# A change to a kernel

A Trainium2 kernel in raw Bass. Each change is traced through the code before it is run; then its result is given, and at the end why.

## The inputs

From the reference program:

~~~python
kernel_name = 'mk_decoder_postln_d1_seqx_r4_70ca60'
~~~

The reference program's inputs, by name, type and shape:

~~~text
x: float32 [64, 256, 256]
ctx_1024: float32 [64, 77, 256]
L0_attn_Wq: float32 [256, 256]
L0_attn_bq: float32 [256]
L0_attn_Wk: float32 [256, 256]
L0_attn_bk: float32 [256]
L0_attn_Wv: float32 [256, 256]
L0_attn_bv: float32 [256]
L0_attn_Wp: float32 [256, 256]
L0_attn_bp: float32 [256]
L0_ffn_weight: float32 [256, 256]
~~~

## The kernel

This version passes the check below. Parts that the changes do not touch are left out, as marked.

~~~python
from contextlib import ExitStack
import concourse.bass as bass
from concourse import mybir
F32 = mybir.dt.float32
F32R = mybir.dt.float32r
BF16 = mybir.dt.bfloat16
ALU = mybir.AluOpType
ACT = mybir.ActivationFunctionType
AX = mybir.AxisListType
P = 128
HEADS = 16
DH = 16
QUADS = 4
PB = 2
SLOTS = 24
HW = 32
NPARTS = 6
KROWS = NPARTS * DH
LEAD = 9.5
EPS = 1e-5
LEVELS = 5
MASK_LOW, MASK_HIGH = 1, 26
KEY_EXP = [i * (MASK_HIGH - MASK_LOW) - 50 for i in range(LEVELS)]
QUERY_EXP = [MASK_HIGH - KEY_EXP[0]] + [MASK_LOW - e for e in KEY_EXP[:-1]]
def decoder_layer(nc, x, ctx_in, wq, bq, wk, bk, wv, bv, wp, bp, wf, out):
    B, S, E = x.shape
    C = ctx_in.shape[1]
    NP = B // PB
    T = S // P
    KT = PB * T
    EC = E // P
    TOK = PB * S
    CP = 80
    SCALE = float(DH) ** -0.5
    assert (T, EC, KT, TOK, HEADS * DH) == (2, 2, 4, 512, E) and 6 * QUADS == SLOTS and NP >= 5
    x_tiles = x.rearrange("b (t p) d -> p (b t) d", p=P)
    out_tiles = out.rearrange("b (t p) d -> p (b t) d", p=P)
    ctx_rows = ctx_in.rearrange("b k d -> k b d")
    with ExitStack() as ctx:
        def sb(name, shape, dt=F32):
            return ctx.enter_context(nc.sbuf_tensor(name, shape, dt))
        def bank(name):
            return ctx.enter_context(nc.psum_tensor(name, [P, 512], F32))
        class Signal:
            def __init__(self, name, per, step=1):
                self.sem = ctx.enter_context(nc.semaphore(name))
                self.per, self.step = per, step
            def value(self, pair, k):
                return pair * (self.per * self.step) + k * self.step
        def need(eng, signal, pair, k):
            v = signal.value(pair, k)
            if isinstance(v, int) and v <= 0:
                return
            eng.wait_ge(signal.sem, v)
        def need_apart(eng, signal, pair, k):
            v = signal.value(pair, k)
            if isinstance(v, int):
                return need(eng, signal, pair, k)
            v = eng.to_reg(v)
            eng.wait_ge(cst, CONSTANTS)
            eng.wait_ge(signal.sem, v)
        ps_av, ps_head = bank("ps_av"), bank("ps_head")
        ps_tail, ps_max, ps_st = ([bank(f"{n}{i}") for i in range(2)] for n in ("ps_tail", "ps_max", "ps_st"))
        ident = sb("ident", [P, P])
# ... lines 65 to 69 left out
        ones = sb("ones", [P, P])
        zeros = sb("zeros", [P, PB * T * 4])
        w_raw = sb("w_raw", [P, 5, EC, E])
        wT_hi = [sb(f"wT_hi{i}", [P, EC, E], F32R) for i in range(4)]
        wT_lo = [sb(f"wT_lo{i}", [P, EC, E], F32R) for i in range(4)]
        wfT = sb("wfT", [P, EC, E], F32R)
        bqk = sb("bqk", [P, 2, EC])
        bv_col = sb("bv_col", [P, EC])
        bv_bc = sb("bv_bc", [P, EC, P])
        bp_row = sb("bp_row", [1, E])
        bias_bc = sb("bias_bc", [P, E])
        wf_abs = sb("wf_abs", [P, 1])
        fscale = sb("fscale", [P, 1])
        wf_half = sb("wf_half", [P, 2])
        xt = sb("xt", [P, KT, E])
# ... lines 85 to 94 left out
        xres = sb("xres", [P, KT, E])
        ctx_sb = sb("ctx_sb", [C, PB, E])
        ctxT = sb("ctxT", [P, PB * EC, CP])
        BLOCKS = TOK // HW
# ... lines 99 to 120 left out
        wp_rows = h2[:, 0:EC, :]
        wf_q, wf_n = h1[:, 0:EC, :], h1[:, EC:2 * EC, :]
        W_IN = 16 * 16
        w_in = Signal("w_in", 1, W_IN)
        x_in = Signal("x_in", 1, 16)
        xres_in = Signal("xres_in", 1, 16)
# ... lines 127 to 130 left out
        mm_xT, mm_qk, mm_v = Signal("mm_xT", 2), Signal("mm_qk", 4), Signal("mm_v", 2)
# ... lines 132 to 144 left out
        z_ok, norm_ok, stats_ok = ([Signal(f"{n}{i}", 2) for i in range(3)] for n in ("z_ok", "norm_ok", "stats_ok"))
# ... lines 146 to 152 left out
        cst = ctx.enter_context(nc.semaphore("cst"))
        CONSTANTS = 12 + 2 * LEVELS + KT
        mask_in = ctx.enter_context(nc.semaphore("mask_in"))
        vcst = ctx.enter_context(nc.semaphore("vcst"))
        prep_mm = ctx.enter_context(nc.semaphore("prep_mm"))
        prep_hi = ctx.enter_context(nc.semaphore("prep_hi"))
        prep_lo = ctx.enter_context(nc.semaphore("prep_lo"))
        wp_ok = ctx.enter_context(nc.semaphore("wp_ok"))
        block = ctx.enter_context(nc.Block())
        def run(eng, iteration):
            iteration(-1, load=True, head=True)
            iteration(0, load=True, head=True, main=True)
            iteration(1, load=True, head=True, main=True, tail=True)
            iteration(2, load=True, head=True, main=True, tail=True, late=True)
            with eng.Fori(3, NP - 2) as p:
                iteration(p, load=True, head=True, main=True, tail=True, late=True)
            iteration(NP - 2, head=True, main=True, tail=True, late=True)
            iteration(NP - 1, main=True, tail=True, late=True)
            iteration(NP, tail=True, late=True)
            iteration(NP + 1, late=True)
        STEPS = [s / 4 for s in range(4 * SLOTS)]
        MAIN_SLOTS = STEPS[::4]
        def max_unit(p, t, main, head):
            if (t + LEAD) % 1:
                return None
            n = int(t + LEAD)
            if n < SLOTS:
                return (p, n) if main else None
            return (p + 1, n - SLOTS) if head else None
        MT_SLOT = {21.75: 0, 27.5: 1, 33.5: 2, 39: 3}
        MT_READ_SLOT = {20.75: 0, 27: 1, 34.75: 2, 38.5: 3}
        MROW_SLOT = {19.75: 0, 26.75: 1, 32: 2, 43: 3}
        AV_SLOT = {7.5: (0, 0), 7.75: (0, 1), 12: (1, 0), 13: (1, 1), 16.5: (2, 0), 19.75: (2, 1),
                   23.25: (3, 0), 24: (3, 1)}
        Y_SLOT = {8: 0, 14.25: 1, 21.25: 2, 23: 3}
        DIV_SLOT = {13.25: 0, 14.75: 1, 21.75: 2, 23.75: 3}
        YNT_SLOT = {17.5: 0, 24.25: 1}
        YNT_HI_SLOT = {21.25: 0, 27.5: 1}
        YNT_LO_SLOT = {24: 0, 27: 1}
        STACK_SLOT = {5.5: (0, 0), 8.25: (0, 1), 9.75: (1, 1), 11: (1, 0), 19.5: (2, 0), 22: (2, 1),
                      23.25: (3, 0), 27.25: (3, 1)}
        X_SLOT = {2.5: 0}
        RES_SLOT = {2.25: 0}
        BIAS_SLOT = {3.5: 0}
        XT_SLOT = {1.5: 0, 3.5: 1}
        XT_HI_SLOT = {1.75: 0, 2.5: 1}
        XT_LO_SLOT = {1.75: 0, 2.5: 1}
        QK_SLOT = {5: (0, 0), 6.5: (0, 1), 11.25: (1, 0), 14.25: (1, 1)}
        QK_HI_SLOT = {4.75: (0, 0), 5.25: (0, 1), 11: (1, 0), 14.75: (1, 1)}
        QK_REST_SLOT = {5.25: (0, 0), 7: (0, 1), 12.25: (1, 0), 16.25: (1, 1)}
        QK_MID_SLOT = {5: (0, 0), 7.5: (0, 1), 16.25: (1, 0), 19.75: (1, 1)}
        QK_COPY_SLOT = {5: (0, 0), 8.25: (0, 1), 11.25: (1, 0), 19.75: (1, 1)}
        QK_LOW_SLOT = {5.75: (0, 0), 7.75: (0, 1), 17.5: (1, 0), 20.75: (1, 1)}
        V_SLOT = {23: 0, 24.25: 1}
        V_READ_SLOT = {23.25: 0, 24.5: 1}
        PROJ_SLOT = {8: 0, 10.25: 1}
        PROJ_READ_SLOT = {9.5: 0, 10.5: 1}
        CTXT_SLOT = {11.5: 0}
        CTXT_READ_SLOT = {12.5: 0}
        STATS_SLOT = {10.75: (0, 0), 11.25: (0, 1), 21.5: (1, 0), 22: (1, 1), 30.25: (2, 0), 31.5: (2, 1)}
        AGGR_SLOT = {11.25: 0, 22: 1, 33.25: 2}
        POW_SLOT = {11.5: 0, 23.5: 1, 34.75: 2}
        NORM_SLOT = {13: (0, 0), 13.75: (0, 1), 24.25: (1, 0), 24.75: (1, 1), 35: (2, 0), 46.5: (2, 1)}
        H1T_SLOT = {15: 0, 16: 1}
        H1T_READ_SLOT = {15: 0, 15.75: 1}
        SCORE_SLOT = {17.5: 0}
        SCORE_MAX_SLOT = {18: 0}
        SOFTMAX_SLOT = {18: 0}
        PT_SLOT = {20.75: 0}
        PT_READ_SLOT = {19.5: 0}
        RSUM_SLOT = {20.5: 0}
        XAV_SLOT = {21.5: 0, 21.75: 1}
        XAV_READ_SLOT = {21.5: 0, 22: 1}
# ... lines 226 to 228 left out
        FFN_SLOT = {28.25: 0, 29.25: 1}
        FFN_READ_SLOT = {28.25: 0, 29.5: 1}
        STORE_SLOT = {36.25: 0, 44.75: 1}
        def heads_at(p, t, main, head):
            return [(p, t + SLOTS)] * main + [(p + 1, t)] * head
        def attention_at(p, t, tail, main):
            return [(p - 1, t + SLOTS)] * tail + [(p, t)] * main
        def tails_at(p, t, tail, late):
            return [(p - 2, t + SLOTS)] * late + [(p - 1, t)] * tail
        HI, HI_COPIES = (0, 2), (slice(1, 3), slice(3, 5))
        MID, MIDS, LOW = (3, 0), (slice(3, 6, 2), slice(0, 6, 5)), (4, 1)
        @block.sync
        def _(sp):
            sp.dma_start(xt[:, :, :], x_tiles[:, 0:KT, :]).then_inc(x_in.sem, 16)
            for i, w in enumerate((wq, wk, wv, wp, wf)):
                sp.dma_start(w_raw[:, i], w.rearrange("(c p) e -> p c e", p=P)).then_inc(w_in.sem, 16)
            with nc.allow_non_contiguous_dma(reason="biases by partition"):
                for i, b in enumerate((bq, bk)):
                    sp.dma_start(bqk[:, i, :], b.rearrange("(c p) -> p c", p=P)).then_inc(w_in.sem, 16)
                bv_rows = bv.rearrange("(c r j d) -> r j d c", r=2, j=4, d=DH)
                for j in range(4):
                    for r in range(2):
                        at = HW * j + DH * r
                        sp.dma_start(bv_col[at:at + DH, :], bv_rows[r, j]).then_inc(w_in.sem, 16)
            sp.dma_start(bp_row[:, :], bp.rearrange("(a e) -> a e", a=1)).then_inc(w_in.sem, 16)
            sp.wait_ge(cst, CONSTANTS)
            for i, first in enumerate((KROWS + 2, KROWS)):
                sp.dma_start(stack[i][first:P, :, :].rearrange("p h (t c) -> p (h t) c", c=P),
                             mask_rows[i][first:P, :].unsqueeze(1).to_broadcast([P - first, HEADS * KT, P]))\
                    .then_inc(mask_in, 16)
            def copy_stack(q, i, pair):
                c = q // 2
# ... lines 261 to 271 left out
            def iteration(p, load=False, head=False, main=False, tail=False, late=False):
                for t in STEPS:
                    if t in X_SLOT and load:
                        need_apart(sp, mm_xT, p + 1, 2)
                        sp.dma_start(xt[:, :, :], x_tiles[:, bass.ds((p + 2) * KT, KT), :])\
                            .then_inc(x_in.sem, 16)
                    for pair, a in tails_at(p, t, tail, late):
                        if a in RES_SLOT:
                            need_apart(sp, z_ok[0], pair - 1, 2)
                            sp.dma_start(xres[:, :, :], x_tiles[:, bass.ds(pair * KT, KT), :])\
                                .then_inc(xres_in.sem, 16)
                            need_apart(sp, mm_xav, pair - 1, 2)
                            sp.dma_start(ctx_sb[:, :, :], ctx_rows[:, bass.ds(pair * PB, PB), :])\
                                .then_inc(ctx_landed.sem, 16)
                    for pair, a in heads_at(p, t, main, head):
                        if a in MROW_SLOT:
                            q = MROW_SLOT[a]
                            need_apart(sp, mT_ok, pair, q + 1)
                            sp.dma_start(stack[0][KROWS:KROWS + 2, 4 * q:4 * q + 4, :], negmax_t[:, :])\
                                .then_inc(mrow_in[q].sem, 16)
                        if a in STACK_SLOT:
                            copy_stack(*STACK_SLOT[a], pair)
                    for pair, a in tails_at(p, t, tail, late):
                        if a in STORE_SLOT:
                            b = STORE_SLOT[a]
                            need_apart(sp, norm_ok[2], pair, 1 + b)
                            sp.dma_start(out_tiles[:, bass.ds(pair * KT + T * b, T), :],
                                         o_sb[:, T * b:T * b + T, :]).then_inc(out_done[b].sem, 16)
            run(sp, iteration)
            for b in range(PB):
                sp.wait_ge(out_done[b].sem, 16 * NP)
        @block.gpsimd
        def _(pool):
            pool.memset(ident[:, :], 0.0).then_inc(cst, 1)
            pool.memset(ident_b[:, :], 0.0).then_inc(cst, 1)
            pool.memset(xmask[:, :, :], 0.0).then_inc(cst, 1)
# ... lines 308 to 341 left out
            def iteration(p, load=False, head=False, main=False, tail=False, late=False):
                for t in STEPS:
# ... lines 344 to 379 left out
                    for pair, a in attention_at(p, t, tail, main):
                        if a in DIV_SLOT:
# ... lines 382 to 384 left out
                            pool.tensor_tensor(out=y_div[:, q // 2, :, q % 2, :], in0=y_raw[:, q % 2, :, 0:DH],
                                               in1=rden[:, q % 2, :].unsqueeze(2).to_broadcast([P, BLOCKS, DH]),
                                               op=ALU.mult).then_inc(div_ok.sem, 1)
                        if a in YNT_LO_SLOT:
                            c = YNT_LO_SLOT[a]
                            need(pool, ynT_hi_ok, pair, c + 1)
                            pool.tensor_tensor(out=ynT_lo[:, c, :], in0=ynT[:, c, :], in1=ynT_hi[:, c, :].bitcast(F32),
                                               op=ALU.subtract).then_inc(ynT_lo_ok.sem, 1)
                    for pair, a in tails_at(p, t, tail, late):
                        if a in BIAS_SLOT:
                            need(pool, xres_in, pair, 1)
                            if isinstance(pair, int) and pair == 0:
                                pool.wait_ge(prep_lo, 5)
                            pool.tensor_tensor(out=xres[:, :, :], in0=xres[:, :, :],
                                               in1=bias_bc[:, :].unsqueeze(1).to_broadcast([P, KT, E]),
                                               op=ALU.add).then_inc(xres_ok.sem, 1)
                        if a in POW_SLOT:
                            ln = POW_SLOT[a]
# ... lines 403 to 406 left out
                            pool.tensor_tensor(out=shift[:, ln], in0=negmean[:, ln], in1=rstd[:, ln],
                                               op=ALU.mult).then_inc(shift_ok[ln].sem, 1)
            run(pool, iteration)
        @block.scalar
        def _(act):
            for i in range(5):
                act.wait_ge(prep_mm, i + 2)
                dst = wfT if i == 4 else wT_hi[i]
                act.activation(dst[:, :, :].rearrange("p c e -> p (c e)"), ps_tail[0][:, :] if i % 2 else ps_head[:, :],
                               ACT.Copy).then_inc(prep_hi, 1)
            def normalize(pair, ln, b):
                z = ln_tiles[ln]
                need(act, shift_ok[ln], pair, 1)
                for k in (T * b, T * b + 1):
                    last = act.activation(z[:, k, :], z[:, k, :], ACT.Identity, bias=shift[:, ln, k:k + 1],
                                          scale=rstd[:, ln, k:k + 1])
                last.then_inc(norm_ok[ln].sem, 1)
            def by_chunk(tile, b):
                return tile[:, :, b * S:(b + 1) * S]
            def banked(b):
                return ps_tail[b][:, :].rearrange("p (c s) -> p c s", s=S)
            def after_attention(pair, a):
                if a in NORM_SLOT:
                    normalize(pair, *NORM_SLOT[a])
                if a in CTXT_READ_SLOT:
                    need(act, mm_ctxT, pair, 1)
                    act.activation(ctxT[:, :, 0:C],
                                   ps_tail[0][:, 0:PB * EC * CP].rearrange("p (n c) -> p n c", c=CP)[:, :, 0:C],
                                   ACT.Copy).then_inc(ctxT_ok.sem, 1)
                if a in H1T_READ_SLOT:
                    b = H1T_READ_SLOT[a]
                    need(act, mm_h1T, pair, b + 1)
                    act.activation(by_chunk(h1T, b), banked(b), ACT.Copy).then_inc(h1T_ok.sem, 1)
                if a in SOFTMAX_SLOT:
                    need(act, nmx_ok, pair, 1)
                    need(act, rsum_ok, pair - 1, 1)
                    for k in range(KT):
                        last = act.activation(p2[:, k, :], sc[:, k, :], ACT.Exp, bias=nmx[:, k:k + 1],
                                              accum_out=ssum[:, k:k + 1])
                    last.then_inc(p2_ok.sem, 1)
                if a in PT_READ_SLOT:
                    need(act, mm_pT, pair, 1)
                    act.activation(p2T[:, :], ps_tail[1][0:C, :], ACT.Copy).then_inc(p2T_ok.sem, 1)
                if a in H2T_HI_SLOT:
                    b = H2T_HI_SLOT[a]
                    need(act, mm_h2T, pair, b + 1)
                    act.activation(by_chunk(h2T_hi, b), banked(b), ACT.Copy).then_inc(h2T_hi_ok.sem, 1)
            def prepare(pair, a):
# ... lines 455 to 465 left out
                if a in XT_HI_SLOT:
                    c = XT_HI_SLOT[a]
                    need(act, mm_xT, pair, c + 1)
                    act.activation(xT_hi[:, c, :], ps_head[:, :], ACT.Copy).then_inc(xT_hi_ok.sem, 1)
                if a in QK_HI_SLOT:
                    c, i = QK_HI_SLOT[a]
# ... lines 472 to 474 left out
                    act.activation(parts[i][:, c, HI[i], :], ps_head[:, :], ACT.Identity,
                                   bias=bqk[:, i, c:c + 1]).then_inc(qk_hi_ok.sem, 1)
                if a in V_READ_SLOT:
                    b = V_READ_SLOT[a]
                    need(act, mm_v, pair, b + 1)
                    need(act, mm_av, pair - 1, 7 + b)
                    act.activation(v_ext[:, T * b:T * b + T, :, 0:DH].rearrange("p t h d -> p (t h) d"),
                                   ps_head[:, :].rearrange("p (n d) -> p n d", d=DH),
                                   ACT.Copy).then_inc(v_ok.sem, 1)
            def iteration(p, load=False, head=False, main=False, tail=False, late=False):
                for t in STEPS:
                    if main and t in MAIN_SLOTS:
                        s = int(t)
                        q = s // 6
                        need(act, mm_st, p, s + 1)
                        need(act, mm_av, p, 2 * q - 2)
                        act.activation(probs[:, q % 2, s % 6, :], ps_st[s % 2][:, :], ACT.Exp,
                                       scale=SCALE).then_inc(exp_ok.sem, 1)
                    for pair, a in attention_at(p, t, tail, main):
                        if a in YNT_HI_SLOT:
                            c = YNT_HI_SLOT[a]
                            need(act, ynT_ok, pair, c + 1)
                            need(act, mm_proj, pair - 1, 2)
                            act.activation(ynT_hi[:, c, :], ynT[:, c, :], ACT.Copy).then_inc(ynT_hi_ok.sem, 1)
                    for pair, a in heads_at(p, t, main, head):
                        prepare(pair, a)
                    for pair, a in tails_at(p, t, tail, late):
                        after_attention(pair, a)
            run(act, iteration)
        @block.vector
        def _(dve):
            steps = [0]
            def step(ins):
                steps[0] += 1
                ins.then_inc(vcst, 1)
                dve.wait_ge(vcst, steps[0])
            dve.memset(v_ext[:, :, :, :], 0.0).then_inc(vcst, 1)
            dve.memset(negmax[:, :], 0.0).then_inc(vcst, 1)
            steps[0] = 2
            dve.wait_ge(vcst, 2)
            step(dve.memset(v_ext[:, :, :, DH:DH + 1], 1.0))
            dve.wait_ge(w_in.sem, W_IN)
            step(dve.tensor_reduce(wf_abs[:, :], w_raw[:, 4], axis=AX.XY, op=ALU.add,
                                   apply_absolute_value=True))
            dve.wait_ge(prep_mm, 1)
            step(dve.tensor_scalar(fscale[:, :], ps_av[:, 0:1], 1.0 / (E * E), EPS, ALU.mult, ALU.max))
            for i, half in enumerate((0.5, -0.5)):
                step(dve.tensor_scalar(wf_half[:, i:i + 1], fscale[:, :], half, None, ALU.mult))
            step(dve.tensor_scalar(wf_q, w_raw[:, 4], wf_half[:, 0:1], None, ALU.is_gt))
            step(dve.tensor_scalar(wf_n, w_raw[:, 4], wf_half[:, 1:2], None, ALU.is_lt))
            step(dve.tensor_tensor(out=wf_q, in0=wf_q, in1=wf_n, op=ALU.subtract))
            for c in range(EC):
                step(dve.tensor_scalar(bv_bc[:, c, :], ones[:, :], bv_col[:, c:c + 1], None, ALU.mult))
            for i in range(4):
                dve.wait_ge(prep_hi, i + 1)
                dve.tensor_tensor(out=wT_lo[i][:, :, :].rearrange("p c e -> p (c e)"),
                                  in0=ps_tail[0][:, :] if i % 2 else ps_head[:, :],
                                  in1=wT_hi[i][:, :, :].rearrange("p c e -> p (c e)").bitcast(F32),
                                  op=ALU.subtract).then_inc(prep_lo, 1)
            dve.wait_ge(prep_mm, 7)
            dve.tensor_copy(bias_bc[:, :], ps_av[:, 0:E]).then_inc(prep_lo, 1)
            def by_chunk(tile, b):
                return tile[:, :, b * S:(b + 1) * S]
            def banked(b):
                return ps_tail[b][:, :].rearrange("p (c s) -> p c s", s=S)
            def after_attention(pair, a):
                if a in H2T_LO_SLOT:
                    b = H2T_LO_SLOT[a]
                    need(dve, h2T_hi_ok, pair, b + 1)
                    dve.tensor_tensor(out=by_chunk(h2T_lo, b), in0=banked(b), in1=by_chunk(h2T_hi, b).bitcast(F32),
                                      op=ALU.subtract).then_inc(h2T_lo_ok.sem, 1)
                if a in FFN_READ_SLOT:
                    b = FFN_READ_SLOT[a]
                    need(dve, mm_ffn, pair, b + 1)
                    need(dve, out_done[b], pair - 1, 1)
                    for k in (T * b, T * b + 1):
                        last = dve.scalar_tensor_tensor(
                            out=o_sb[:, k, :], in0=ps_tail[b][:, (k % T) * E:(k % T + 1) * E],
                            scalar=fscale[:, 0:1], in1=h2[:, k, :], op0=ALU.mult, op1=ALU.add)
                    last.then_inc(z_ok[2].sem, 1)
                if a in PROJ_READ_SLOT:
                    b = PROJ_READ_SLOT[a]
                    need(dve, mm_proj, pair, b + 1)
                    need(dve, xres_ok, pair, 1)
                    dve.tensor_tensor(out=h1[:, T * b:T * b + T, :].rearrange("p t e -> p (t e)"),
                                      in0=ps_tail[b][:, :],
                                      in1=xres[:, T * b:T * b + T, :].rearrange("p t e -> p (t e)"),
                                      op=ALU.add).then_inc(z_ok[0].sem, 1)
                if a in SCORE_MAX_SLOT:
                    need(dve, mm_sc, pair, 1)
                    dve.tensor_tensor(out=sc[:, :, :],
                                      in0=ps_tail[0][:, 0:KT * CP].rearrange("p (k c) -> p k c", c=CP)[:, :, 0:C],
                                      in1=xmask[:, :, :], op=ALU.add).then_inc(sc_ok.sem, 1)
                    need(dve, sc_ok, pair, 1)
                    dve.tensor_reduce(nmx[:, :], sc[:, :, :], axis=AX.X, op=ALU.max, negate=True)\
                        .then_inc(nmx_ok.sem, 1)
                if a in RSUM_SLOT:
                    need(dve, p2_ok, pair, 1)
                    dve.reciprocal(rsum[:, :], ssum[:, :]).then_inc(rsum_ok.sem, 1)
                if a in XAV_READ_SLOT:
                    b = XAV_READ_SLOT[a]
                    need(dve, rsum_ok, pair, 1)
                    need(dve, mm_xav, pair, b + 1)
                    for k in (T * b, T * b + 1):
                        last = dve.scalar_tensor_tensor(
                            out=h2[:, k, :], in0=ps_tail[b][:, (k % T) * E:(k % T + 1) * E],
                            scalar=rsum[:, k:k + 1], in1=h1[:, k, :], op0=ALU.mult, op1=ALU.add)
                    last.then_inc(z_ok[1].sem, 1)
                if a in STATS_SLOT:
                    ln, b = STATS_SLOT[a]
                    need(dve, z_ok[ln], pair, 1 + b)
                    for k in (T * b, T * b + 1):
                        last = dve.bn_stats(bnst[:, ln, k, :], ln_tiles[ln][:, k, :])
                    last.then_inc(stats_ok[ln].sem, 1)
                if a in AGGR_SLOT:
                    ln = AGGR_SLOT[a]
                    need_apart(dve, stats_ok[ln], pair, 2)
                    for k in range(KT):
                        last = dve.bn_aggr(mv[:, ln, k, :], bnst[:, ln, k, :])
                    last.then_inc(mv_ok[ln].sem, 1)
                    need(dve, mv_ok[ln], pair, 1)
                    dve.tensor_scalar(vareps[:, ln], mv[:, ln, :, 1], EPS, None, ALU.add)
                    dve.tensor_scalar(negmean[:, ln], mv[:, ln, :, 0], -1.0, None, ALU.mult).then_inc(var_ok[ln].sem, 1)
            def prepare(pair, a):
                if a in XT_LO_SLOT:
                    c = XT_LO_SLOT[a]
                    need(dve, xT_hi_ok, pair, c + 1)
                    dve.tensor_tensor(out=xT_lo[:, c, :], in0=ps_head[:, :], in1=xT_hi[:, c, :].bitcast(F32),
                                      op=ALU.subtract).then_inc(xT_lo_ok.sem, 1)
                if a in QK_REST_SLOT:
                    c, i = QK_REST_SLOT[a]
# ... lines 606 to 611 left out
            def iteration(p, load=False, head=False, main=False, tail=False, late=False):
                for t in STEPS:
                    unit = max_unit(p, t, main, head)
                    if unit:
                        pair, n = unit
                        q, b, u = n // 6, n // 3 % 2, n % 3
                        need(dve, mm_max, pair, n + 1)
                        if n % 6 == 0:
                            need(dve, negmax_ok, pair, q - 1)
                        m = rowmax[:, q % 2, b]
                        out, cols = (m[:, 0, :], P) if u == 0 else (m[:, 1, 2 * u - 2:2 * u], S)
                        dve.tensor_reduce(out, ps_max[n % 2][:, :].rearrange("p (j c) -> p j c", c=cols),
                                          axis=AX.X, op=ALU.max, negate=True).then_inc(max_ok.sem, 1)
                    for pair, a in attention_at(p, t, tail, main):
                        if a in Y_SLOT:
                            q = Y_SLOT[a]
                            need(dve, mm_av, pair, 2 * q + 2)
                            need(dve, div_ok, pair, q - 1)
                            dve.transpose(y_raw[:, q % 2].rearrange("p k r -> p (k r)"), ps_av[:, :])\
                                .then_inc(y_ok.sem, 1)
                            need(dve, y_ok, pair, q + 1)
                            dve.reciprocal(rden[:, q % 2, :], y_raw[:, q % 2, :, DH]).then_inc(rden_ok.sem, 1)
                        if a in YNT_SLOT:
                            c = YNT_SLOT[a]
                            need(dve, div_ok, pair, 2 * c + 2)
                            need(dve, ynT_lo_ok, pair - 1, c + 1)
                            dve.transpose(ynT[:, c, :], y_div[:, c].rearrange("p k r d -> p (k r d)"))\
                                .then_inc(ynT_ok.sem, 1)
                    for pair, a in heads_at(p, t, main, head):
                        prepare(pair, a)
                    for pair, a in tails_at(p, t, tail, late):
                        after_attention(pair, a)
            run(dve, iteration)
        @block.tensor
        def _(pe):
            def three_passes(dst, st_hi, st_lo, mv_hi, mv_lo, chunks):
                n = 0
                for c in range(chunks):
                    for a, m in ((st_hi, mv_hi), (st_hi, mv_lo), (st_lo, mv_hi)):
                        last = pe.matmul(dst, a(c), m(c), start=(n == 0), stop=(n == 3 * chunks - 1))
                        n += 1
                return last
            pe.wait_ge(cst, 11)
            pe.wait_ge(vcst, 4)
            pe.matmul(ps_av[:, 0:1], ones[:, :], wf_abs[:, :], start=True, stop=True).then_inc(prep_mm, 1)
            pe.wait_ge(w_in.sem, W_IN)
            def transpose_weights(i, src):
                dst = ps_tail[0] if i % 2 else ps_head
                for ci in range(EC):
                    for co in range(EC):
                        last = pe.transpose(dst[:, ci * E + co * P:ci * E + co * P + P],
                                            src[:, co, ci * P:(ci + 1) * P], ident[:, :])
                last.then_inc(prep_mm, 1)
            for i in range(4):
                if i >= 2:
                    pe.wait_ge(prep_lo, i - 1)
                if i == 3:
                    pe.wait_ge(wp_ok, 2 * EC)
                transpose_weights(i, wp_rows if i == 3 else w_raw[:, i])
            pe.wait_ge(vcst, 12)
            pe.wait_ge(prep_lo, 4)
            transpose_weights(4, wf_q)
            n = 0
            for c in range(EC):
                for part in (wT_hi[3], wT_lo[3]):
                    pe.matmul(ps_av[:, 0:E], bv_bc[:, c, :], part[:, c, :].bitcast(F32), start=(n == 0), stop=False)
                    n += 1
            pe.matmul(ps_av[:, 0:E], ones[0:1, :], bp_row[:, :], start=False, stop=True).then_inc(prep_mm, 1)
            pe.wait_ge(prep_hi, 5)
            pe.wait_ge(prep_lo, 5)
            pe.wait_ge(mask_in, 32)
            def after_attention(pair, a):
# ... lines 684 to 699 left out
                if a in PROJ_SLOT:
                    b = PROJ_SLOT[a]
                    need(pe, ynT_lo_ok, pair, 2)
# ... lines 703 to 744 left out
            def transpose_batch(src, b):
                for c in range(EC):
                    for t in range(T):
                        last = pe.transpose(ps_tail[b][:, (c * T + t) * P:(c * T + t + 1) * P],
                                            src[:, T * b + t, c * P:(c + 1) * P], ident[:, :])
                return last
# ... lines 751 to 769 left out
            def prepare(pair, a):
# ... lines 771 to 776 left out
                if a in XT_SLOT:
                    c = XT_SLOT[a]
                    if c == 0:
                        need(pe, x_in, pair, 1)
# ... lines 781 to 783 left out
                    for k in range(KT):
                        last = pe.transpose(ps_head[:, k * P:(k + 1) * P], xt[:, k, c * P:(c + 1) * P], ident[:, :])
                    last.then_inc(mm_xT.sem, 1)
                if a in QK_SLOT:
                    c, i = QK_SLOT[a]
                    n = 2 * c + i + 1
                    if n == 1:
# ... lines 791 to 797 left out
                if a in V_SLOT:
# ... lines 799 to 809 left out
            def iteration(p, load=False, head=False, main=False, tail=False, late=False):
                for t in STEPS:
                    if main and t in MAIN_SLOTS:
                        s = int(t)
                        q, b, u = s // 6, s // 3 % 2, s % 3
                        if s % 6 == 0:
                            need(pe, mrow_in[q], p, 1)
                        need(pe, exp_ok, p, s - 1)
                        t0 = b * S
                        for j in (range(4) if u == 2 else range(2 * u, 2 * u + 2)):
                            h = 4 * q + j
                            if u == 2:
                                keys, queries, at = slice(t0 + P, t0 + S), slice(t0 + P, t0 + S), P * j
                            else:
                                keys, queries, at = slice(t0, t0 + P), slice(t0, t0 + S), S * (j % 2)
                            last = pe.matmul(ps_st[s % 2][:, at:at + queries.stop - queries.start],
                                             stack[1][0:KROWS + 2, h, keys], stack[0][0:KROWS + 2, h, queries],
                                             start=True, stop=True)
                        last.then_inc(mm_st.sem, 1)
                    unit = max_unit(p, t, main, head)
                    if unit:
                        pair, n = unit
                        q, b, u = n // 6, n // 3 % 2, n % 3
                        if n % 6 == 0:
                            for i in range(2):
                                need(pe, stack_in[q][i], pair, stack_in[q][i].per)
                        need(pe, max_ok, pair, n - 1)
                        t0 = b * S
                        first, second = slice(t0, t0 + P), slice(t0 + P, t0 + S)
                        for j in range(4):
                            if u == 0:
                                h, queries, keys, depth = 4 * q + j, first, first, P
                            else:
                                h, queries, keys, depth = (4 * q + 2 * u - 2 + j // 2, second,
                                                           *((first, KROWS), (second, P))[j % 2])
                            last = pe.matmul(ps_max[n % 2][:, P * j:P * j + P], stack[0][0:depth, h, queries],
                                             stack[1][0:depth, h, keys], start=True, stop=True)
                        last.then_inc(mm_max.sem, 1)
                    for pair, a in attention_at(p, t, tail, main):
                        if a in AV_SLOT:
                            attend(pair, *AV_SLOT[a])
                    for pair, a in heads_at(p, t, main, head):
                        prepare(pair, a)
                    for pair, a in tails_at(p, t, tail, late):
                        after_attention(pair, a)
            run(pe, iteration)
_INS = ["x", "ctx_1024", "L0_attn_Wq", "L0_attn_bq", "L0_attn_Wk", "L0_attn_bk", "L0_attn_Wv", "L0_attn_bv",
        "L0_attn_Wp", "L0_attn_bp", "L0_ffn_weight"]
def kernel(**inputs):
# ... lines 859 to 864 left out
    for name in _INS:
        a = _np.ascontiguousarray(inputs[name])
        arrays[f"in_{name}"] = a
        args.append(nc.dram_tensor(f"in_{name}", a.shape, _mybir.dt.from_np(a.dtype), kind="ExternalInput").ap())
    shape = inputs["x"].shape
    args.append(nc.dram_tensor("out_0", shape, _mybir.dt.float32, kind="ExternalOutput").ap())
# ... lines 871 to 874 left out
~~~

## The check

Each version is built for the chip and then run in the instruction-level simulator with its race detector on. The run must end, and the outputs must be finite and agree with the reference within bounds. A version can fail by a data race, a semaphore race, a deadlock, NaN or inf, wrong values, a read of memory that it has not written, or a refusal by the build. The simulator fills memory that was never written with NaN and refuses most reads of bytes that still belong to an earlier tile.

## Change 1, to the kernel above

~~~diff
--- before.py
+++ after.py
@@ -31,6 +31,7 @@
     EC = E // P
     TOK = PB * S
     CP = 80
+    XBUF = 3
     SCALE = float(DH) ** -0.5
     assert (T, EC, KT, TOK, HEADS * DH) == (2, 2, 4, 512, E) and 6 * QUADS == SLOTS and NP >= 5
     x_tiles = x.rearrange("b (t p) d -> p (b t) d", p=P)
@@ -81,7 +82,7 @@
         wf_abs = sb("wf_abs", [P, 1])
         fscale = sb("fscale", [P, 1])
         wf_half = sb("wf_half", [P, 2])
-        xt = sb("xt", [P, KT, E])
+        xt = sb("xt", [P, XBUF, KT, E])
         xT_hi = sb("xT_hi", [P, EC, TOK], F32R)
         xT_lo = sb("xT_lo", [P, EC, TOK], F32R)
         parts = [sb(f"parts{i}", [P, EC, NPARTS, TOK], BF16) for i in range(2)]
@@ -92,7 +93,6 @@
         negmax = sb("negmax", [P, P], BF16)
         negmax_t = sb("negmax_t", [2 * 4 * KT, P], BF16)
         probs = sb("probs", [P, 2, 6, 512])
-        xres = sb("xres", [P, KT, E])
         ctx_sb = sb("ctx_sb", [C, PB, E])
         ctxT = sb("ctxT", [P, PB * EC, CP])
         BLOCKS = TOK // HW
@@ -120,10 +120,10 @@
         ln_tiles = (h1, h2, o_sb)
         wp_rows = h2[:, 0:EC, :]
         wf_q, wf_n = h1[:, 0:EC, :], h1[:, EC:2 * EC, :]
-        W_IN = 16 * 16
+        WQK_IN, W_IN = 16 * 4, 16 * 12
+        wqk_in = Signal("wqk_in", 1, WQK_IN)
         w_in = Signal("w_in", 1, W_IN)
         x_in = Signal("x_in", 1, 16)
-        xres_in = Signal("xres_in", 1, 16)
         ctx_landed = Signal("ctx_landed", 1, 16)
         stack_in = [[Signal(f"{n}_stack_in{q}", 4 + (n == "q"), 16) for n in "qk"] for q in range(QUADS)]
         mrow_in = [Signal(f"mrow_in{q}", 1, 16) for q in range(QUADS)]
@@ -164,7 +164,7 @@
             iteration(0, load=True, head=True, main=True)
             iteration(1, load=True, head=True, main=True, tail=True)
             iteration(2, load=True, head=True, main=True, tail=True, late=True)
-            with eng.Fori(3, NP - 2) as p:
+            for p in range(3, NP - 2):
                 iteration(p, load=True, head=True, main=True, tail=True, late=True)
             iteration(NP - 2, head=True, main=True, tail=True, late=True)
             iteration(NP - 1, main=True, tail=True, late=True)
@@ -239,12 +239,14 @@
         MID, MIDS, LOW = (3, 0), (slice(3, 6, 2), slice(0, 6, 5)), (4, 1)
         @block.sync
         def _(sp):
-            sp.dma_start(xt[:, :, :], x_tiles[:, 0:KT, :]).then_inc(x_in.sem, 16)
-            for i, w in enumerate((wq, wk, wv, wp, wf)):
-                sp.dma_start(w_raw[:, i], w.rearrange("(c p) e -> p c e", p=P)).then_inc(w_in.sem, 16)
+            sp.dma_start(xt[:, 0, :, :], x_tiles[:, 0:KT, :]).then_inc(x_in.sem, 16)
+            for i, w in enumerate((wq, wk)):
+                sp.dma_start(w_raw[:, i], w.rearrange("(c p) e -> p c e", p=P)).then_inc(wqk_in.sem, 16)
             with nc.allow_non_contiguous_dma(reason="biases by partition"):
                 for i, b in enumerate((bq, bk)):
-                    sp.dma_start(bqk[:, i, :], b.rearrange("(c p) -> p c", p=P)).then_inc(w_in.sem, 16)
+                    sp.dma_start(bqk[:, i, :], b.rearrange("(c p) -> p c", p=P)).then_inc(wqk_in.sem, 16)
+                for i, w in enumerate((wv, wp, wf)):
+                    sp.dma_start(w_raw[:, 2 + i], w.rearrange("(c p) e -> p c e", p=P)).then_inc(w_in.sem, 16)
                 bv_rows = bv.rearrange("(c r j d) -> r j d c", r=2, j=4, d=DH)
                 for j in range(4):
                     for r in range(2):
@@ -272,14 +274,11 @@
             def iteration(p, load=False, head=False, main=False, tail=False, late=False):
                 for t in STEPS:
                     if t in X_SLOT and load:
-                        need_apart(sp, mm_xT, p + 1, 2)
-                        sp.dma_start(xt[:, :, :], x_tiles[:, bass.ds((p + 2) * KT, KT), :])\
+                        need_apart(sp, z_ok[0], p + 2 - XBUF, 2)
+                        sp.dma_start(xt[:, (p + 2) % XBUF, :, :], x_tiles[:, bass.ds((p + 2) * KT, KT), :])\
                             .then_inc(x_in.sem, 16)
                     for pair, a in tails_at(p, t, tail, late):
                         if a in RES_SLOT:
-                            need_apart(sp, z_ok[0], pair - 1, 2)
-                            sp.dma_start(xres[:, :, :], x_tiles[:, bass.ds(pair * KT, KT), :])\
-                                .then_inc(xres_in.sem, 16)
                             need_apart(sp, mm_xav, pair - 1, 2)
                             sp.dma_start(ctx_sb[:, :, :], ctx_rows[:, bass.ds(pair * PB, PB), :])\
                                 .then_inc(ctx_landed.sem, 16)
@@ -392,11 +391,11 @@
                                                op=ALU.subtract).then_inc(ynT_lo_ok.sem, 1)
                     for pair, a in tails_at(p, t, tail, late):
                         if a in BIAS_SLOT:
-                            need(pool, xres_in, pair, 1)
+                            need(pool, mm_xT, pair, 2)
                             if isinstance(pair, int) and pair == 0:
                                 pool.wait_ge(prep_lo, 5)
-                            pool.tensor_tensor(out=xres[:, :, :], in0=xres[:, :, :],
-                                               in1=bias_bc[:, :].unsqueeze(1).to_broadcast([P, KT, E]),
+                            xb = xt[:, pair % XBUF, :, :]
+                            pool.tensor_tensor(out=xb, in0=xb, in1=bias_bc[:, :].unsqueeze(1).to_broadcast([P, KT, E]),
                                                op=ALU.add).then_inc(xres_ok.sem, 1)
                         if a in POW_SLOT:
                             ln = POW_SLOT[a]
@@ -409,10 +408,10 @@
             run(pool, iteration)
         @block.scalar
         def _(act):
-            for i in range(5):
-                act.wait_ge(prep_mm, i + 2)
+            def weight_high(i):
+                act.wait_ge(prep_mm, i + 1 + (i >= 2))
                 dst = wfT if i == 4 else wT_hi[i]
-                act.activation(dst[:, :, :].rearrange("p c e -> p (c e)"), ps_tail[0][:, :] if i % 2 else ps_head[:, :],
+                act.activation(dst[:, :, :].rearrange("p c e -> p (c e)"), ps_tail[i % 2][:, :],
                                ACT.Copy).then_inc(prep_hi, 1)
             def normalize(pair, ln, b):
                 z = ln_tiles[ln]
@@ -463,10 +462,14 @@
                     need(act, rest_ok, pair, 2 * c + i + 1)
                     act.activation(parts[i][:, c, MIDS[i], :], rest[:, i:i + 1, :].to_broadcast([P, 2, TOK]),
                                    ACT.Copy).then_inc(mid_ok.sem, 1)
+                    if pair == 0 and (c, i) != (0, 0):
+                        weight_high(2 * c + i + 1)
                 if a in XT_HI_SLOT:
                     c = XT_HI_SLOT[a]
                     need(act, mm_xT, pair, c + 1)
                     act.activation(xT_hi[:, c, :], ps_head[:, :], ACT.Copy).then_inc(xT_hi_ok.sem, 1)
+                    if pair == 0:
+                        weight_high(c)
                 if a in QK_HI_SLOT:
                     c, i = QK_HI_SLOT[a]
                     need(act, mm_qk, pair, 2 * c + i + 1)
@@ -513,26 +516,24 @@
             steps[0] = 2
             dve.wait_ge(vcst, 2)
             step(dve.memset(v_ext[:, :, :, DH:DH + 1], 1.0))
-            dve.wait_ge(w_in.sem, W_IN)
-            step(dve.tensor_reduce(wf_abs[:, :], w_raw[:, 4], axis=AX.XY, op=ALU.add,
-                                   apply_absolute_value=True))
-            dve.wait_ge(prep_mm, 1)
-            step(dve.tensor_scalar(fscale[:, :], ps_av[:, 0:1], 1.0 / (E * E), EPS, ALU.mult, ALU.max))
-            for i, half in enumerate((0.5, -0.5)):
-                step(dve.tensor_scalar(wf_half[:, i:i + 1], fscale[:, :], half, None, ALU.mult))
-            step(dve.tensor_scalar(wf_q, w_raw[:, 4], wf_half[:, 0:1], None, ALU.is_gt))
-            step(dve.tensor_scalar(wf_n, w_raw[:, 4], wf_half[:, 1:2], None, ALU.is_lt))
-            step(dve.tensor_tensor(out=wf_q, in0=wf_q, in1=wf_n, op=ALU.subtract))
-            for c in range(EC):
-                step(dve.tensor_scalar(bv_bc[:, c, :], ones[:, :], bv_col[:, c:c + 1], None, ALU.mult))
-            for i in range(4):
+            def weight_low(i):
                 dve.wait_ge(prep_hi, i + 1)
-                dve.tensor_tensor(out=wT_lo[i][:, :, :].rearrange("p c e -> p (c e)"),
-                                  in0=ps_tail[0][:, :] if i % 2 else ps_head[:, :],
+                dve.tensor_tensor(out=wT_lo[i][:, :, :].rearrange("p c e -> p (c e)"), in0=ps_tail[i % 2][:, :],
                                   in1=wT_hi[i][:, :, :].rearrange("p c e -> p (c e)").bitcast(F32),
                                   op=ALU.subtract).then_inc(prep_lo, 1)
-            dve.wait_ge(prep_mm, 7)
-            dve.tensor_copy(bias_bc[:, :], ps_av[:, 0:E]).then_inc(prep_lo, 1)
+            def ternary_weights():
+                dve.wait_ge(w_in.sem, W_IN)
+                step(dve.tensor_reduce(wf_abs[:, :], w_raw[:, 4], axis=AX.XY, op=ALU.add,
+                                       apply_absolute_value=True))
+                dve.wait_ge(prep_mm, 3)
+                step(dve.tensor_scalar(fscale[:, :], ps_av[:, 0:1], 1.0 / (E * E), EPS, ALU.mult, ALU.max))
+                for i, half in enumerate((0.5, -0.5)):
+                    step(dve.tensor_scalar(wf_half[:, i:i + 1], fscale[:, :], half, None, ALU.mult))
+                step(dve.tensor_scalar(wf_q, w_raw[:, 4], wf_half[:, 0:1], None, ALU.is_gt))
+                step(dve.tensor_scalar(wf_n, w_raw[:, 4], wf_half[:, 1:2], None, ALU.is_lt))
+                step(dve.tensor_tensor(out=wf_q, in0=wf_q, in1=wf_n, op=ALU.subtract))
+                for c in range(EC):
+                    step(dve.tensor_scalar(bv_bc[:, c, :], ones[:, :], bv_col[:, c:c + 1], None, ALU.mult))
             def by_chunk(tile, b):
                 return tile[:, :, b * S:(b + 1) * S]
             def banked(b):
@@ -558,7 +559,7 @@
                     need(dve, xres_ok, pair, 1)
                     dve.tensor_tensor(out=h1[:, T * b:T * b + T, :].rearrange("p t e -> p (t e)"),
                                       in0=ps_tail[b][:, :],
-                                      in1=xres[:, T * b:T * b + T, :].rearrange("p t e -> p (t e)"),
+                                      in1=xt[:, pair % XBUF, T * b:T * b + T, :].rearrange("p t e -> p (t e)"),
                                       op=ALU.add).then_inc(z_ok[0].sem, 1)
                 if a in SCORE_MAX_SLOT:
                     need(dve, mm_sc, pair, 1)
@@ -601,6 +602,8 @@
                     need(dve, xT_hi_ok, pair, c + 1)
                     dve.tensor_tensor(out=xT_lo[:, c, :], in0=ps_head[:, :], in1=xT_hi[:, c, :].bitcast(F32),
                                       op=ALU.subtract).then_inc(xT_lo_ok.sem, 1)
+                    if pair == 0:
+                        weight_low(c)
                 if a in QK_REST_SLOT:
                     c, i = QK_REST_SLOT[a]
                     n = 2 * c + i + 1
@@ -609,6 +612,11 @@
                     dve.scalar_tensor_tensor(out=rest[:, i, :], in0=ps_head[:, :], scalar=bqk[:, i, c:c + 1],
                                              in1=parts[i][:, c, HI[i], :], op0=ALU.add, op1=ALU.subtract)\
                         .then_inc(rest_ok.sem, 1)
+                    if pair == 0:
+                        if n == 2:
+                            ternary_weights()
+                        elif n > 2:
+                            weight_low(n - 1)
             def iteration(p, load=False, head=False, main=False, tail=False, late=False):
                 for t in STEPS:
                     unit = max_unit(p, t, main, head)
@@ -629,6 +637,9 @@
                             need(dve, div_ok, pair, q - 1)
                             dve.transpose(y_raw[:, q % 2].rearrange("p k r -> p (k r)"), ps_av[:, :])\
                                 .then_inc(y_ok.sem, 1)
+                            if pair == 0 and q == 0:
+                                dve.wait_ge(prep_mm, 7)
+                                dve.tensor_copy(bias_bc[:, :], ps_tail[1][:, 0:E]).then_inc(prep_lo, 1)
                             need(dve, y_ok, pair, q + 1)
                             dve.reciprocal(rden[:, q % 2, :], y_raw[:, q % 2, :, DH]).then_inc(rden_ok.sem, 1)
                         if a in YNT_SLOT:
@@ -652,34 +663,41 @@
                         n += 1
                 return last
             pe.wait_ge(cst, 11)
-            pe.wait_ge(vcst, 4)
-            pe.matmul(ps_av[:, 0:1], ones[:, :], wf_abs[:, :], start=True, stop=True).then_inc(prep_mm, 1)
-            pe.wait_ge(w_in.sem, W_IN)
             def transpose_weights(i, src):
-                dst = ps_tail[0] if i % 2 else ps_head
                 for ci in range(EC):
                     for co in range(EC):
-                        last = pe.transpose(dst[:, ci * E + co * P:ci * E + co * P + P],
+                        last = pe.transpose(ps_tail[i % 2][:, ci * E + co * P:ci * E + co * P + P],
                                             src[:, co, ci * P:(ci + 1) * P], ident[:, :])
                 last.then_inc(prep_mm, 1)
-            for i in range(4):
-                if i >= 2:
-                    pe.wait_ge(prep_lo, i - 1)
-                if i == 3:
+            def first_xT(c):
+                if c == 0:
+                    pe.wait_ge(wqk_in.sem, WQK_IN)
+                    transpose_weights(0, w_raw[:, 0])
+                    transpose_weights(1, w_raw[:, 1])
+            def first_qk(n):
+                if n == 2:
+                    pe.wait_ge(vcst, 4)
+                    pe.matmul(ps_av[:, 0:1], ones[:, :], wf_abs[:, :], start=True, stop=True).then_inc(prep_mm, 1)
+                    pe.wait_ge(w_in.sem, W_IN)
+                    pe.wait_ge(prep_lo, 1)
+                    transpose_weights(2, w_raw[:, 2])
+                elif n == 3:
+                    pe.wait_ge(prep_lo, 2)
                     pe.wait_ge(wp_ok, 2 * EC)
-                transpose_weights(i, wp_rows if i == 3 else w_raw[:, i])
-            pe.wait_ge(vcst, 12)
-            pe.wait_ge(prep_lo, 4)
-            transpose_weights(4, wf_q)
-            n = 0
-            for c in range(EC):
-                for part in (wT_hi[3], wT_lo[3]):
-                    pe.matmul(ps_av[:, 0:E], bv_bc[:, c, :], part[:, c, :].bitcast(F32), start=(n == 0), stop=False)
-                    n += 1
-            pe.matmul(ps_av[:, 0:E], ones[0:1, :], bp_row[:, :], start=False, stop=True).then_inc(prep_mm, 1)
-            pe.wait_ge(prep_hi, 5)
-            pe.wait_ge(prep_lo, 5)
-            pe.wait_ge(mask_in, 32)
+                    transpose_weights(3, wp_rows)
+                elif n == 4:
+                    pe.wait_ge(vcst, 12)
+                    pe.wait_ge(prep_lo, 3)
+                    transpose_weights(4, wf_q)
+            def bias_row():
+                pe.wait_ge(prep_lo, 4)
+                n = 0
+                for c in range(EC):
+                    for part in (wT_hi[3], wT_lo[3]):
+                        pe.matmul(ps_tail[1][:, 0:E], bv_bc[:, c, :], part[:, c, :].bitcast(F32),
+                                  start=(n == 0), stop=False)
+                        n += 1
+                pe.matmul(ps_tail[1][:, 0:E], ones[0:1, :], bp_row[:, :], start=False, stop=True).then_inc(prep_mm, 1)
             def after_attention(pair, a):
                 if a in H2T_SLOT:
                     b = H2T_SLOT[a]
@@ -699,6 +717,9 @@
                     last.then_inc(mm_ffn.sem, 1)
                 if a in PROJ_SLOT:
                     b = PROJ_SLOT[a]
+                    if pair == 0 and b == 0:
+                        pe.wait_ge(prep_hi, 5)
+                        pe.wait_ge(prep_lo, 5)
                     need(pe, ynT_lo_ok, pair, 2)
                     need(pe, z_ok[2], pair - 1, b + 1)
                     for t in range(T):
@@ -782,11 +803,15 @@
                     else:
                         need(pe, xT_lo_ok, pair, 1)
                     for k in range(KT):
-                        last = pe.transpose(ps_head[:, k * P:(k + 1) * P], xt[:, k, c * P:(c + 1) * P], ident[:, :])
+                        last = pe.transpose(ps_head[:, k * P:(k + 1) * P], xt[:, pair % XBUF, k, c * P:(c + 1) * P], ident[:, :])
                     last.then_inc(mm_xT.sem, 1)
+                    if pair == 0:
+                        first_xT(c)
                 if a in QK_SLOT:
                     c, i = QK_SLOT[a]
                     n = 2 * c + i + 1
+                    if pair == 0 and n <= 2:
+                        pe.wait_ge(prep_lo, n)
                     if n == 1:
                         need(pe, xT_lo_ok, pair, 2)
                     else:
@@ -795,6 +820,8 @@
                     three_passes(ps_head[:, :],
                                  lambda k: wT_hi[i][:, k, out_c], lambda k: wT_lo[i][:, k, out_c],
                                  lambda k: xT_hi[:, k, :], lambda k: xT_lo[:, k, :], EC).then_inc(mm_qk.sem, 1)
+                    if pair == 0:
+                        first_qk(n)
                 if a in V_SLOT:
                     b = V_SLOT[a]
                     if b == 0:
@@ -807,6 +834,8 @@
                                             lambda c: xT_hi[:, c, tok], lambda c: xT_lo[:, c, tok],
                                             lambda c: wT_hi[2][:, c, :], lambda c: wT_lo[2][:, c, :], EC)
                     last.then_inc(mm_v.sem, 1)
+                    if pair == 0 and b == 1:
+                        bias_row()
             def iteration(p, load=False, head=False, main=False, tail=False, late=False):
                 for t in STEPS:
                     if main and t in MAIN_SLOTS:
@@ -830,6 +859,8 @@
                     if unit:
                         pair, n = unit
                         q, b, u = n // 6, n // 3 % 2, n % 3
+                        if pair == 0 and n == 0:
+                            pe.wait_ge(mask_in, 32)
                         if n % 6 == 0:
                             for i in range(2):
                                 need(pe, stack_in[q][i], pair, stack_in[q][i].per)
~~~

### Trace

1. The hunks in order.
- `XBUF = 3`. `xt` becomes [P, 3, KT, E], and `xres` and `xres_in` go.
- `w_in` splits into `wqk_in` (64) and `w_in` (192).
- `Fori(3, NP - 2)` becomes a Python `range`.
- SP: the first loads are re-signalled. The X load waits on `z_ok[0]` of pair p+2-XBUF and writes slot (p+2)%3. The `xres` load goes.
- Pool: the bias is added in place in `xt[:, pair % XBUF]`, after `mm_xT`.
- ACT, DVE, PE: weight preparation moves into pair 0's head, through `ps_tail[0/1]`. `bias_row` uses `ps_tail[1]`. The `prep_*` and `mask_in` waits move.
- DVE projection and PE x transposes read `xt[:, pair % XBUF]`.

2. Load counts. `wqk_in` gets wq, wk, bq, bk: 4 × 16 = 64. `w_in` gets 3 weights, 8 bv pieces and bp: 12 × 16 = 192. Both match. `bqk` is first read by ACT after `mm_qk` 1. PE issues that product after `wait_ge(wqk_in.sem, 64)` in `first_xT(0)`, so the read is ordered.

3. `prep_mm` values: transposes 0 and 1 give 1 and 2, the `wf_abs` matmul gives 3, transposes 2, 3, 4 give 4, 5, 6, and `bias_row` gives 7. `weight_high(i)` waits on i+1+(i>=2) = 1, 2, 4, 5, 6. `ternary_weights` waits on 3 before reading `ps_av`. DVE waits on 7 before copying `bias_bc`. All agree.

4. Does the moved preparation block itself?
- ACT runs `weight_high(0)` and `(1)` at 1.75 and 2.5. DVE follows with `weight_low`, so `prep_lo` reaches 2, which is what the QK product with n = 2 needs.
- `first_qk(2)` waits on `vcst` 4, given by the reduction in `ternary_weights` after `rest_ok` 2. That needs `mm_qk` 2, already issued, and the `w_in` loads.
- `first_qk(3)` needs `prep_lo` 2 and `wp_ok`. `first_qk(4)` needs `vcst` 12 and `prep_lo` 3. The steps count 3 initial, 1 reduction, 1 fscale, 2 halves, 3 ternary and 2 `bv_bc` = 12. `weight_low(2)` runs at the third QK rest and follows `weight_high(2)`.
- `weight_low(3)` at 16.25 needs `weight_high(3)` in ACT's QK_MID (1, 0), which needs `rest_ok` 3 and `prep_mm` 5.
No cycle is visible here, subject to omitted lines in `prepare`.

5. Bank reuse in `ps_tail`. Transposes 2 and 3 overwrite banks 0 and 1 after `prep_lo` 1 and 2, and each low part follows the high read of the same bank. Transpose 4 follows `prep_lo` 3. `bias_row` follows `prep_lo` 4. The first projection waits on `prep_hi` 5 and `prep_lo` 5 before writing, so the `wfT` and `bias_bc` reads have ended.

6. Does `x_in` still name one load? Iteration -1 at t = 2.5 issues pair 1's load with `z_ok[0].value(-2, 2)` = -2, which is no wait. The printed SP lines before it wait only on `cst`. Pair 0's load may still be in flight while PE waits on `x_in` 16. The Trainium skill's DMA page says loads in flight sharing one semaphore can fill each other's count, because completion is not FIFO per issuing engine. Formerly `mm_xT` of the earlier pair separated them. This stays a possible ambiguity, dependent on timing and on how the detector treats one queue.

7. Buffer reuse in `xt`. The load for pair p+2 overwrites the slot of pair p-1, since (p+2)%3 = (p-1)%3. It waits for `z_ok[0]` of pair p-1, count 2. The data are protected, but when does that signal come? `tails_at` gives (p - 1, t) under `tail`, so the increments come from DVE in the same iteration p, at a = 9.5 and 10.5. SP waits at t = 2.5 of that iteration. The question is whether the other engines can reach 10.5 without SP.

8. First trips by hand.
- Iteration -1: value(-2, 2) = -2, skipped. Pair 1 goes to slot 1.
- Iteration 0: value(-1, 2) = 0, skipped. Pair 2 goes to slot 2.
- Iteration 1: value(0, 2) = 2. SP waits for `z_ok[0]` >= 2 before loading pair 3 into slot 0. Nothing but `PROJ_READ_SLOT` increments `z_ok[0]`, and pair 0's tail first runs in iteration 1, so the semaphore is 0 there.

9. What SP still owes after that wait. In iteration 1, `heads_at` yields (1, t + 24). `MROW_SLOT` has 26.75: 1, which is t = 2.75, pair 1, q = 1: the DMA that increments `mrow_in[1]` for pair 1. `STACK_SLOT` 27.25: (3, 1) falls at t = 3.25. Both come after t = 2.5 in SP's program, and a blocked sequencer wait holds everything behind it.

10. What PE needs first. In iteration 1 at t = 6, s = 6 and q = 1, so `need(pe, mrow_in[q], p, 1)` waits for value(1, 1) = 32. Pair 0's DMA gave only 16, and pair 1's is the one at t = 2.75. PE therefore stops at t = 6. `PROJ_SLOT` is {8: 0, 10.25: 1}, both later in PE's own stream, so `mm_proj` for pair 0 never rises.

11. Closing the circle. DVE's projection read waits on `mm_proj` pair 0, so `z_ok[0]` remains 0. SP waits on `z_ok[0]`, PE on `mrow_in[1]`, and DVE's projection read needs `mm_proj`. Even without that row wait, the max unit n = 18 at t = 8.5 needs all of `stack_in[3]` for pair 1, including the copy at t = 3.25, and it precedes the second projection at 10.25. Could another engine supply either? `mrow_in` is incremented only by the SP DMA, and the omitted preparation cannot move SP past its printed wait. The old `xres` load asked for `z_ok[0]` of pair p-2, already done an iteration earlier, so it had no such circle.

12. Remaining places. `ds` with Python integers suits the unrolled loop. Pool's in-place add waits for both x transposes of its pair, and the projection waits on `xres_ok`, so those accesses are ordered. `xt` grows from 4 KiB to 12 KiB per partition and `xres` gives back 4 KiB. The whole total cannot be formed from the printed lines.

13. Weighing. The circle in iteration 1 is closed on every schedule, because each wait sits in program order ahead of the increment the others need. The shared `x_in` count is earlier in the program but only possible. The forecast is a hang, with a semaphore race report as the lesser alternative.

Verdict before the run: it deadlocks (chance of passing: 3 in 100).

### Result

The version failed with a semaphore race.

~~~text
SemaphoreRace: SP (I-72) increments semaphore 102:x_in from 16 to 32 and is not ordered after PE (I-16723)'s wait for it >= 16, which can be met by SP (I-52) (incremented it to 16) and also by this update: on hardware the wait may pass after either.
~~~

## Trying a fix

Step 6 found it: SP's second `x_in` load, I-72, takes 16 to 32 unordered with PE's wait for 16; restoring the `mm_xT` wait orders them. Steps 8 to 11 give the circle behind it, so `X_SLOT` moves past 10.5.

~~~diff
--- before.py
+++ after.py
@@ -192,5 +192,5 @@
         STACK_SLOT = {5.5: (0, 0), 8.25: (0, 1), 9.75: (1, 1), 11: (1, 0), 19.5: (2, 0), 22: (2, 1),
                       23.25: (3, 0), 27.25: (3, 1)}
-        X_SLOT = {2.5: 0}
+        X_SLOT = {12: 0}
         RES_SLOT = {2.25: 0}
         BIAS_SLOT = {3.5: 0}
@@ -275,4 +275,5 @@
                 for t in STEPS:
                     if t in X_SLOT and load:
+                        need_apart(sp, mm_xT, p + 1, 2)
                         need_apart(sp, z_ok[0], p + 2 - XBUF, 2)
                         sp.dma_start(xt[:, (p + 2) % XBUF, :, :], x_tiles[:, bass.ds((p + 2) * KT, KT), :])\
~~~

Each load now follows the x transposes of the preceding pair, hence PE's `x_in` wait. At 12, SP has already issued the row DMA of 2.75 and the stack copy of 3.25, so PE can project and DVE can raise `z_ok[0]`. The load still precedes its reader in the next iteration. The tile sizes and semaphore count stay the same. Left-out waits or a further fault in the moved preparation are the main risk. Chance of passing: 82 in 100.

The patched version passed the check.

The run confirms that the two hunks together pass; neither was tested alone, and the patched version was not run on a chip. The patch cures both orders. "Each load now follows the x transposes of the preceding pair" holds of the loads at `X_SLOT`; pair 0's load has no preceding pair. From iteration 1 on, `z_ok[0]` already implies the restored wait. A semaphore per slot at `x_in` would be another place to mend.

## Why change 1 failed

The rule behind the message: an increment that could also meet a wait must be ordered after that wait, or after the increments which that wait counted. In iteration -1 nothing orders I-72 after either.

Before the change, `need_apart(sp, mm_xT, p + 1, 2)` supplied that order in iteration -1: it asked for `mm_xT` >= 2, which PE reaches only after its wait on `x_in`.

A chip could be harmed. The Trainium skill's DMA page says two transfers in flight on one semaphore can fill each other's count, so PE could transpose bytes of pair 0 that have not landed.

The trace in hindsight. Step 6 found the reported place, including the value -2 and the lost `mm_xT` wait, but called it "a possible ambiguity, dependent on timing and on how the detector treats one queue". Step 13 repeated "only possible" and ranked the hang first. The check lists semaphore races as a failure in themselves. Issuing both loads from SP does not order their completions, as the page cited in step 6 already implied. The missing wait stands in iteration -1, two iterations before the circle of steps 8 to 11, and is certain from the printed lines.

That circle recounts correctly, but no run showed it: the race was reported first, and the circle alone was not run. The patched version does not have it, because `X_SLOT = {12: 0}` puts SP's wait after the projection reads at 9.5 and 10.5 and after the DMAs that PE needed.

To carry over. When a single buffer filled by DMA becomes several and the wait before the load moves to an older pair, evaluate that wait for the first trips. If it vanishes, and nothing else orders the later load's increment after the reader's wait or after the earlier load's increment, the two loads race on their shared completion semaphore, whatever hang lies later.
